# A change to a kernel

A Trainium2 kernel in Tile for eight cores. Each change is traced through the code before it is run; then its result is given, and at the end why.

## The inputs

From the reference program:

~~~python
kernel_name = 'mk_cond_seq_d2_seqx_r4_deab61'
~~~

The reference program's inputs, by name, type and shape, before any split over the cores:

~~~text
x: bfloat16 [128, 64, 288]
cond_1152: bfloat16 [128, 288]
L0_cond_w_mod: bfloat16 [288, 1728]
L0_cond_b_mod: bfloat16 [1728]
L0_cond_w_qkv: bfloat16 [288, 864]
L0_cond_b_qkv: bfloat16 [864]
L0_cond_g_q: bfloat16 [18]
L0_cond_g_k: bfloat16 [18]
L0_cond_w_proj: bfloat16 [288, 288]
L0_cond_b_proj: bfloat16 [288]
L0_cond_w1: bfloat16 [288, 1152]
L0_cond_b1: bfloat16 [1152]
L0_cond_w2: bfloat16 [1152, 288]
L0_cond_b2: bfloat16 [288]
L1_cond_W_qkv: bfloat16 [288, 864]
L1_cond_b_qkv: bfloat16 [864]
L1_cond_W_proj: bfloat16 [288, 288]
L1_cond_b_proj: bfloat16 [288]
L1_cond_W_fc1: bfloat16 [288, 1152]
L1_cond_b_fc1: bfloat16 [1152]
L1_cond_W_fc2: bfloat16 [1152, 288]
L1_cond_b_fc2: bfloat16 [288]
L1_cond_W_ada: bfloat16 [288, 1728]
L1_cond_b_ada: bfloat16 [1728]
~~~

## The kernel

This version passes the check below.

~~~python
import contextlib
import heapq
import numpy as np
import ml_dtypes
import concourse.bass as bass
import concourse.tile as tile
from concourse import mybir
BF = mybir.dt.bfloat16
F32 = mybir.dt.float32
ACT = mybir.ActivationFunctionType
ALU = mybir.AluOpType
AX = mybir.AxisListType
NT = 8
H = 288
EPS = 1e-6
EXPSET = "natural_log_exp_and_others"
GELUSET = "gelu_apprx_tanh_and_others"
HOP = 0.13
MLP_LAG = 3.0
def input_shard_spec():
    ax = ("core_a", "core_b", "hbm")
    return {"x": (ax, None, None), "cond_1152": (ax, None)}
class Tok:
    def __init__(self, pool):
        self.pool, self.idx, self.left = pool, None, 0
    def __call__(self):
        return self.pool.bufs[self.idx]
class Pool:
    def __init__(self, bufs):
        self.bufs, self.free = bufs, list(range(len(bufs)))
    def tok(self):
        return Tok(self)
class Op:
    __slots__ = ("eng", "dur", "lat", "fn", "deps", "toks", "alloc", "tab", "prio", "seq", "end", "ndep", "succ",
                 "rt", "nbytes", "grp")
class Sched:
    def __init__(self):
        self.ops, self.lastw, self.readers = [], {}, {}
    def add(self, eng, dur, fn, r=(), w=(), tab=None, prio=0.0, nbytes=0, grp=None):
        o = Op()
        o.eng, o.dur, o.fn, o.tab, o.prio, o.seq = eng, dur, fn, tab, prio, len(self.ops)
        o.nbytes, o.grp = nbytes, grp
        o.lat = HOP
        o.deps, o.toks, o.alloc, o.succ, o.end = set(), [], [], [], None
        for key in list(r) + list(w):
            if isinstance(key, Tok):
                if key not in o.toks:
                    o.toks.append(key)
                    if key.left == 0:
                        o.alloc.append(key)
                    key.left += 1
        for key in r:
            if key in self.lastw:
                o.deps.add(self.lastw[key])
            self.readers.setdefault(key, []).append(o)
        for key in w:
            if key in self.lastw:
                o.deps.add(self.lastw[key])
            for p in self.readers.get(key, ()):
                if p is not o:
                    o.deps.add(p)
            self.lastw[key], self.readers[key] = o, []
        self.ops.append(o)
        return o
    def run(self):
        for o in self.ops:
            o.ndep = len(o.deps)
            o.rt = 0.0
            for d in o.deps:
                d.succ.append(o)
        engs = sorted({o.eng for o in self.ops})
        ready = {e: [] for e in engs}
        free_at = {e: 0.0 for e in engs}
        pend = []
        events = [0.0]
        for o in self.ops:
            if o.ndep == 0:
                heapq.heappush(pend, (0.0, o.seq, o))
        table, dmafree, frees, left = "E", 0.0, [], len(self.ops)
        gelu_left = {}
        for o in self.ops:
            if o.grp is not None:
                gelu_left[o.grp] = gelu_left.get(o.grp, 0) + 1
        cur = None
        order, now = [], 0.0
        while left:
            while pend and pend[0][0] <= now + 1e-9:
                o = heapq.heappop(pend)[2]
                ready[o.eng].append(o)
            while frees and frees[0][0] <= now + 1e-9:
                k = heapq.heappop(frees)[2]
                k.pool.free.append(k.idx)
            prog = False
            for e in engs:
                if free_at[e] > now + 1e-9 or not ready[e]:
                    continue
                best = None
                for o in ready[e]:
                    need = {}
                    for k in o.alloc:
                        need[k.pool] = need.get(k.pool, 0) + 1
                    if any(len(p.free) < n for p, n in need.items()):
                        continue
                    key = o.prio
                    if o.tab and o.tab != table:
                        if o.tab == "E" and cur is not None and gelu_left.get(cur, 0) > 0:
                            key += 2.0
                            if now - o.rt < 4.0:
                                continue
                        elif now - o.rt < 0.8:
                            continue
                        else:
                            key += 0.5
                    if best is None or (key, o.seq) < best[0]:
                        best = ((key, o.seq), o)
                if best is None:
                    continue
                o = best[1]
                ready[e].remove(o)
                start = now
                if o.tab and o.tab != table:
                    table = o.tab
                    start += 1.3
                    order.append(table)
                if o.grp is not None:
                    cur = o.grp
                    gelu_left[cur] -= 1
                for k in o.alloc:
                    k.idx = k.pool.free.pop(0)
                order.append(o)
                fin = start + o.dur
                free_at[e] = fin
                if o.nbytes:
                    dmafree = max(dmafree, fin + 0.9) + o.nbytes / 330e3
                    fin = dmafree + 1.0
                o.end = fin
                heapq.heappush(events, free_at[e])
                for k in o.toks:
                    k.left -= 1
                    if k.left == 0:
                        heapq.heappush(frees, (fin + HOP, len(order) * 8 + o.toks.index(k), k))
                        heapq.heappush(events, fin + HOP)
                for s in o.succ:
                    s.ndep -= 1
                    s.rt = max(s.rt, fin + o.lat)
                    if s.ndep == 0:
                        heapq.heappush(pend, (s.rt, s.seq, s))
                        heapq.heappush(events, s.rt)
                        if s.tab:
                            for dt in (0.8, 4.0):
                                heapq.heappush(events, s.rt + dt)
                left -= 1
                prog = True
            if not prog:
                while events and events[0] <= now + 1e-9:
                    heapq.heappop(events)
                if not events:
                    raise RuntimeError("schedule deadlock: " + str([(o.eng, o.seq, o.prio) for e in engs for o in ready[e]]))
                now = heapq.heappop(events)
        self.total = max(o.end for o in self.ops)
        return order
def kernel(tc, ins, outs):
    nc = tc.nc
    PE, V, A, G, SP = nc.tensor, nc.vector, nc.scalar, nc.gpsimd, nc.sync
    ident_d = nc.inline_tensor(np.eye(128, dtype=ml_dtypes.bfloat16), name="ident_c")
    oh_d = nc.inline_tensor(np.repeat(np.eye(16, dtype=ml_dtypes.bfloat16), 64, axis=1), name="onehot_c")
    def lay(L, names):
        return {k: ins[f"L{L}_cond_{n}"] for k, n in zip(
            ("w_mod", "b_mod", "w_qkv", "b_qkv", "w_proj", "b_proj", "w1", "b1", "w2", "b2"), names)}
    D = [lay(0, ("w_mod", "b_mod", "w_qkv", "b_qkv", "w_proj", "b_proj", "w1", "b1", "w2", "b2")),
         lay(1, ("W_ada", "b_ada", "W_qkv", "b_qkv", "W_proj", "b_proj", "W_fc1", "b_fc1", "W_fc2", "b_fc2"))]
    NQ = [864, 1312]
    def tmm(n): return max(n * 0.000513, 0.03) + 0.002
    def tv(n): return (64 + n) / 960.0
    def ta(n): return (100 + n) / 1200.0
    def tg(n): return 0.1 + n * 0.0021
    sc = Sched()
    add = sc.add
    with contextlib.ExitStack() as es:
        cst = es.enter_context(tc.tile_pool(name="cst", bufs=1))
        dr = es.enter_context(tc.tile_pool(name="dr", bufs=1, space=bass.MemoryType.DRAM))
        ps = es.enter_context(tc.tile_pool(name="ps", bufs=1, space=bass.MemoryType.PSUM))
        es.enter_context(tc.manual_schedule())
        def mkpool(name, shape, dt, n):
            return Pool([cst.tile(shape, dt, name=f"{name}{i}") for i in range(n)])
        S = ps.tile([128, 4, 512], F32, name="S")
        pmm = Pool([ps.tile([128, 512], F32, name=f"mm{i}") for i in range(4)])
        pS1, pS2 = Pool([S]), Pool([S])
        ident = cst.tile([128, 128], BF, name="ident")
        x_sb = cst.tile([128, NT, H], BF, name="x_sb")
        xo = cst.tile([128, NT, H], BF, name="xo")
        cT = cst.tile([97, 3, 16], BF, name="cT")
        zT = [cst.tile([112, 3, NT, 128], BF, name=f"zT{i}") for i in range(2)]
        ones0 = cst.tile([128, 128], BF, name="ones0")
        gcol = cst.tile([128, 2], BF, name="gcol")
        gk = cst.tile([128, 1], F32, name="gk")
        mhalf = cst.tile([128, 1], F32, name="mhalf")
        sT = cst.tile([97, 3, 16], BF, name="sT")
        sil = cst.tile([96, 3, 16], F32, name="sil")
        wmod = cst.tile([97, 3, 1728], BF, name="wmod")
        stg = cst.tile([112, 3, 864], BF, name="stg")
        W = [dict(qkv=cst.tile([112, 3, NQ[L]], BF, name=f"wqkv{L}"),
                  proj=cst.tile([97, 3, H], BF, name=f"wproj{L}"),
                  w1=cst.tile([112, 3, 1152], BF, name=f"w1{L}"),
                  w2=cst.tile([128, 9, H], BF, name=f"w2{L}"),
                  b2=cst.tile([128, H], BF, name=f"b2{L}")) for L in range(2)]
        scX = [[cst.tile([96, 3, 16, 64], BF, name=f"scx{L}{i}") for i in range(2)] for L in range(2)]
        gt = [cst.tile([128, NT, 576], BF, name=f"gt{L}") for L in range(2)]
        gd = [dr.tile([16, 576], BF, name=f"gd{L}") for L in range(2)]
        p_s6 = mkpool("s6", [128, 6], F32, 4)
        p_mv = mkpool("mv", [128, 2], F32, 6)
        p_rs = mkpool("rs", [128, 1], F32, 6)
        p_z = mkpool("z", [128, H], BF, 4)
        p_qk = mkpool("qk", [128, 2, H], F32, 3)
        p_sq = mkpool("sq", [128, 2, H], BF, 2)
        p_ss = mkpool("ss", [128, 32], F32, 3)
        p_qn = mkpool("qn", [128, 2, 16, 32], BF, 3)
        p_vv = mkpool("vv", [128, 16, 19], BF, 5)
        p_oT = mkpool("oT", [97, 3, 128], BF, 3)
        p_q = mkpool("qT", [128, 4, 128], BF, 4)
        p_k = mkpool("kT", [128, 4, 128], BF, 4)
        p_m = mkpool("m", [128, 16], BF, 3)
        p_mT = mkpool("mT", [16, 128], BF, 3)
        p_at = mkpool("at", [128, 4, 4, 64], BF, 3)
        p_rc = mkpool("rc", [128, 16], F32, 3)
        p_on = mkpool("on", [128, H], BF, 3)
        p_rt = mkpool("rt", [128, H], BF, 3)
        p_hT = mkpool("hT", [128, 9, 256], BF, 3)
        p_gs = mkpool("gs", [16, 576], BF, 1)
        p_scs = mkpool("scs", [96, 3, 16], BF, 2)
        p_sh = mkpool("sh", [96, 3, 112], BF, 2)
        p_wsm = mkpool("wsm", [112, 32], F32, 2)
        p_ev = mkpool("every", [128, 8, 2 * H], BF, 2)
        A.preload_act_table_set(EXPSET)
        def dma(q, out, in_, w, nbytes, r=(), prio=-50.0):
            eng = {"SP": SP, "ACT": A}[q]
            add(q, 0.56 if q == "SP" else 0.1, lambda: eng.dma_start(out=out, in_=in_), r=r, w=w, nbytes=nbytes, prio=prio)
        def load_mod(L, q, prio):
            for k in range(3):
                dma(q, wmod[0:96, k, :], D[L]["w_mod"][96 * k:96 * k + 96, :], [("wmod", k)], 96 * 3456, prio=prio)
            dma(q, wmod[96:97, 2, :], D[L]["b_mod"][:].unsqueeze(0), [("wmod", 3)], 3456, prio=prio)
        def load_rest(L, q, prio):
            w, d = W[L], D[L]
            dma(q, w["proj"][0:96, :, :], d["w_proj"][:, :].rearrange("(k f) n -> f k n", k=3), [("proj", L)], 170000, prio=prio)
            dma(q, w["proj"][96:97, 2, :], d["b_proj"][:].unsqueeze(0), [("projb", L)], 600, prio=prio)
            dma(q, w["w1"][0:96, :, :], d["w1"][:, :].rearrange("(k f) n -> f k n", k=3), [("w1", L)], 663000, prio=prio)
            dma(q, w["w1"][96:112, 2, :], d["b1"][:].partition_broadcast(16), [("w1b", L)], 40000, prio=prio)
            dma(q, w["w2"][:, :, :], d["w2"][:, :].rearrange("(k f) n -> f k n", k=9), [("w2", L)], 663000, prio=prio)
            dma(q, w["b2"][0:1, :], d["b2"][:].unsqueeze(0), [("b2", L)], 600, prio=prio)
        for k in range(3):
            dma("ACT", cT[0:96, k, :], ins["cond_1152"][:, 96 * k:96 * k + 96].rearrange("b f -> f b"), [("cT", k)], 10000, prio=-60)
        load_mod(0, "SP", -59)
        xv = ins["x"][:].rearrange("(t b) n d -> (b n) t d", b=2)
        dma("ACT", x_sb[:, 0:2, :], xv[:, 0:2, :], [("x", 0), ("x", 1)], 147000, prio=-58)
        dma("ACT", ident[:], ident_d[:], ["ident"], 32768, prio=-57)
        dma("ACT", W[0]["qkv"][0:96, :, :], D[0]["w_qkv"][:, :].rearrange("(k f) n -> f k n", k=3), [("wq0", k) for k in range(3)], 498000, prio=-57)
        dma("ACT", W[0]["qkv"][96:112, 2, :], D[0]["b_qkv"][:].partition_broadcast(16), [("wq0", 3)], 28000, prio=-57)
        dma("SP", x_sb[:, 2:8, :], xv[:, 2:8, :], [("x", t) for t in range(2, 8)], 442000, prio=-55)
        for i in range(2):
            dma("ACT", zT[i][96:112, 2, :, :], oh_d[:].rearrange("b (t p) -> b t p", t=NT), [("oh", i)], 32768, prio=-56)
        add("DVE", 0.1, lambda: V.memset(gcol[:], 1.0), w=["gcol"], prio=-60)
        for j in range(4):
            for ci, nm in enumerate(("L0_cond_g_q", "L0_cond_g_k")):
                dma("SP", gcol[32 * j:32 * j + 18, ci:ci + 1], ins[nm][:].unsqueeze(1), [("gcol", j, ci)], 100, r=["gcol"], prio=-54)
        add("DVE", 0.1, lambda: V.tensor_tensor(gk[:], gcol[:, 0:1], gcol[:, 1:2], ALU.mult),
            r=[("gcol", j, ci) for j in range(4) for ci in range(2)], w=["gk"], prio=-20)
        for L in range(2):
            add("Pool", 0.3, lambda L=L: G.memset(W[L]["b2"][:], 0.0), w=[("b2", L)], prio=-60)
        load_rest(0, "SP", -50)
        add("Pool", 2.0, lambda: G.memset(W[1]["qkv"][:, 0:2, 0:1024], 0.0), w=[("wq1", 0), ("wq1", 1)], prio=-30)
        add("Pool", 1.0, lambda: G.memset(W[1]["qkv"][:, 2, 0:1024], 0.0), w=[("wq1", 2)], prio=-30)
        dma("SP", stg[0:96, :, :], D[1]["w_qkv"][:, :].rearrange("(k f) n -> f k n", k=3), ["stg"], 498000, prio=-45)
        dma("SP", stg[96:112, 2, :], D[1]["b_qkv"][:].partition_broadcast(16), ["stgb"], 28000, prio=-45)
        for k in range(3):
            rr = 112 if k == 2 else 96
            def f(k=k, rr=rr):
                G.tensor_copy(W[1]["qkv"][0:rr, k, 0:1024].rearrange("f (h e) -> f h e", e=32)[:, :, 0:18],
                              stg[0:rr, k, 0:576].rearrange("f (h e) -> f h e", e=18))
            add("Pool", 1.3, f, r=["stg", "stgb"], w=[("wq1", k)], prio=4.0)
            def f(k=k, rr=rr):
                G.tensor_copy(W[1]["qkv"][0:rr, k, 1024:1312], stg[0:rr, k, 576:864])
            add("Pool", 0.7, f, r=["stg", "stgb"], w=[("wq1v", k)], prio=4.0)
        add("DVE", 0.1, lambda: V.memset(W[1]["qkv"][96:112, 2, 512 + 18:1024:32], 1.0), w=[("wq1", 2)], prio=4.0)
        def zero_ones():
            V.memset(ones0[:], 0.0)
            V.memset(ones0[0:1, :], 1.0)
            V.memset(mhalf[:], -0.5)
            V.memset(sT[96:97, :, :], 1.0)
        add("DVE", 0.4, zero_ones, w=["ones0", "mhalf", "sT1"], prio=-60)
        for i in range(3):
            def f(i=i):
                G.memset(p_qn.bufs[i][:], 0.0)
                G.memset(p_qn.bufs[i][:, 1, :, 18:19], 1.0)
            add("Pool", 1.2, f, w=["init_qn"], prio=-59)
        for i in range(5):
            add("Pool", 0.2, lambda i=i: G.memset(p_vv.bufs[i][:, :, 18:19], 1.0), w=["init_vv"], prio=-58)
        for i in range(3):
            add("Pool", 0.2, lambda i=i: G.memset(p_oT.bufs[i][96:97, 2, :], 1.0), w=["init_oT"], prio=-58)
        for i in range(2):
            add("Pool", 0.4, lambda i=i: G.memset(p_sh.bufs[i][:], 0.0), w=["init_sh"], prio=-59)
        cks = [("cT", k) for k in range(3)]
        add("ACT", 0.15, lambda: A.activation(sil[:], cT[0:96], ACT.Exp, scale=-1.0), r=cks, w=["sil"], tab="E", prio=-40)
        add("DVE", 0.12, lambda: V.tensor_scalar(sil[:], sil[:], 1.0, None, ALU.add), w=["sil"], prio=-40)
        add("DVE", 0.12, lambda: V.reciprocal(sil[:], sil[:]), w=["sil"], prio=-40)
        add("DVE", 0.12, lambda: V.tensor_tensor(sT[0:96], cT[0:96], sil[:], ALU.mult), r=cks + ["sil", "sT1"], w=["sT"], prio=-40)
        w0 = W[0]["qkv"]
        for k in range(3):
            r = 112 if k == 2 else 96
            v4 = w0[0:r, k, 0:576].rearrange("f (h e) -> f h e", e=18)
            sm = p_wsm.tok()
            rk = [("wq0", k)] + ([("wq0", 3)] if k == 2 else [])
            add("DVE", tv(576), lambda r=r, v4=v4, sm=sm: V.tensor_reduce(sm()[0:r], v4, axis=AX.X, op=ALU.add), r=rk, w=[sm], prio=-35)
            add("DVE", 0.1, lambda r=r, sm=sm: V.tensor_scalar(sm()[0:r], sm()[0:r], 1.0 / 18.0, None, ALU.mult), w=[sm], prio=-35)
            add("DVE", tv(576), lambda r=r, v4=v4, sm=sm: V.tensor_tensor(
                v4, v4, sm()[0:r].unsqueeze(2).to_broadcast([r, 32, 18]), ALU.subtract), r=[sm], w=rk, prio=-35)
        def emit_mod(L, prio):
            w = W[L]
            wm = [("wmod", k) for k in range(4)]
            for i in range(2):
                pt = pmm.tok()
                def f(pt=pt, i=i):
                    p = pt()[0:96, 0:96].rearrange("p (v c b) -> p v c b", v=2, c=3)
                    for v in range(2):
                        vec = 3 * i + v
                        for c in range(3):
                            for k in range(3):
                                r = 97 if k == 2 else 96
                                PE.matmul(p[:, v, c, :], wmod[0:r, k, vec * H + 96 * c: vec * H + 96 * c + 96],
                                          sT[0:r, k, :], start=(k == 0), stop=(k == 2))
                add("PE", 18 * 0.05, f, r=wm + ["sT"], w=[pt], prio=prio + i)
                scs, sh = p_scs.tok(), p_sh.tok()
                add("DVE", 0.12, lambda pt=pt, scs=scs: V.tensor_scalar(
                    scs()[:], pt()[0:96, 48:96].rearrange("p (c b) -> p c b", c=3), 1.0, None, ALU.add), r=[pt], w=[scs], prio=prio + i)
                add("DVE", 0.12, lambda pt=pt, sh=sh: V.tensor_copy(
                    sh()[:, :, 96:112], pt()[0:96, 0:48].rearrange("p (c b) -> p c b", c=3)), r=[pt, "init_sh"], w=[sh], prio=prio + i)
                eng, ee = ("DVE", V) if L == 0 and i == 0 else ("Pool", G)
                for k in range(3):
                    add(eng, 1.1 if eng == "DVE" else 1.9, lambda scs=scs, i=i, k=k, ee=ee: ee.tensor_copy(
                        scX[L][i][:, k], scs()[:, k].unsqueeze(2).to_broadcast([96, 16, 64])), r=[scs], w=[("scx", L, i)], prio=prio + i)
                wt = w["qkv"] if i == 0 else w["w1"]
                if i == 0:
                    chunks = [(0, 432), (432, 432)] if L == 0 else [(0, 512), (512, 512), (1024, 288)]
                    rk = [(f"wq{L}", k) for k in range(4)] + [("wq1v", k) for k in range(3)]
                else:
                    chunks = [(0, 384), (384, 384), (768, 384)]
                    rk = [("w1", L), ("w1b", L)]
                for ci, (c0, n) in enumerate(chunks):
                    p2 = pmm.tok()
                    def f(p2=p2, sh=sh, c0=c0, n=n, wt=wt):
                        for k in range(3):
                            PE.matmul(p2()[0:112, 0:n], sh()[:, k, :], wt[0:96, k, c0:c0 + n], start=(k == 0), stop=(k == 2))
                    add("PE", 3 * tmm(n), f, r=[sh] + rk, w=[p2], prio=prio + i)
                    add("DVE", tv(n), lambda p2=p2, c0=c0, n=n, wt=wt: V.tensor_tensor(
                        wt[96:112, 2, c0:c0 + n], p2()[96:112, 0:n], wt[96:112, 2, c0:c0 + n], ALU.add),
                        r=[p2], w=[("wrow", L, i, ci)], prio=prio + i)
            gs = p_gs.tok()
            for i, vec in enumerate((2, 5)):
                pg = pmm.tok()
                def f(pg=pg, vec=vec):
                    for k in range(3):
                        r = 97 if k == 2 else 96
                        PE.matmul(pg()[0:16, 0:H], sT[0:r, k, :], wmod[0:r, k, vec * H:vec * H + H], start=(k == 0), stop=(k == 2))
                add("PE", 3 * tmm(H), f, r=wm + ["sT"], w=[pg], prio=prio)
                add("ACT", ta(H), lambda pg=pg, i=i, gs=gs: A.copy(gs()[:, i * H:(i + 1) * H], pg()[0:16, 0:H]), r=[pg], w=[gs], prio=prio)
            add("SP", 0.56, lambda gs=gs: SP.dma_start(out=gd[L][:], in_=gs()[:]), r=[gs], w=[("gd", L)], nbytes=20000, prio=prio)
            for b in range(2):
                src = gd[L][:].rearrange("(t b) n -> b t n", b=2)[b]
                dma("SP", gt[L][64 * b:64 * b + 64, :, :], src.partition_broadcast(64), [("gt", L, b)], 590000, r=[("gd", L)], prio=prio)
        def ln(L, i, t, prio):
            xs = x_sb[:, t, :]
            s6, mv, rs, z, tz = p_s6.tok(), p_mv.tok(), p_rs.tok(), p_z.tok(), pmm.tok()
            add("DVE", 0.37, lambda: V.bn_stats(s6()[:], xs), r=[("x", t)], w=[s6], prio=prio)
            add("DVE", 0.08, lambda: V.bn_aggr(mv()[:], s6()[:]), r=[s6], w=[mv], prio=prio)
            add("Pool", 0.18, lambda: G.tensor_scalar(rs()[:], mv()[:, 1:2], EPS, None, ALU.add), r=[mv], w=[rs], prio=prio)
            add("Pool", 0.5, lambda: G.tensor_tensor(rs()[:], rs()[:], mhalf[:], ALU.pow), r=["mhalf"], w=[rs], prio=prio)
            add("DVE", 0.27, lambda: V.tensor_scalar(z()[:], xs, mv()[:, 0:1], rs()[:], ALU.subtract, ALU.mult),
                r=[("x", t), mv, rs], w=[z], prio=prio)
            def f():
                o = tz()[:].bitcast(BF)
                for k in range(3):
                    PE.transpose(o[0:96, 128 * k:128 * k + 128], z()[:, 96 * k:96 * k + 96], ident[:])
            add("PE", 0.2, f, r=[z, "ident"], w=[tz], prio=prio)
            add("DVE", 0.27, lambda: V.tensor_tensor(
                zT[i][0:96, :, t, :], tz()[:].bitcast(BF)[0:96, 0:384].rearrange("p (k n) -> p k n", k=3),
                scX[L][i][:].rearrange("f k (t b) n -> f k t (b n)", b=2)[:, :, t, :], ALU.mult),
                r=[tz, ("scx", L, i), ("oh", i)], w=[("zT", i, t)], prio=prio)
        def attn(L, t):
            prio = 8.0 * L + t
            ln(L, 0, t, prio)
            z, w = zT[0], W[L]["qkv"]
            rr = lambda k: 112 if k == 2 else 96
            zk = [("zT", 0, t)] + [("wrow", L, 0, c) for c in range(2 + L)] + [(f"wq{L}", k) for k in range(3)]
            voff = 576 if L == 0 else 1024
            q, kk, vv = p_q.tok(), p_k.tok(), p_vv.tok()
            if L == 0:
                qk, sq, ss, qn, tq = p_qk.tok(), p_sq.tok(), p_ss.tok(), p_qn.tok(), pmm.tok()
                for g in range(2):
                    p = pmm.tok()
                    def f(p=p, g=g):
                        for k in range(3):
                            PE.matmul(p()[:, 0:H], z[0:rr(k), k, t, :], w[0:rr(k), k, g * H:(g + 1) * H], start=(k == 0), stop=(k == 2))
                    add("PE", 3 * tmm(H), f, r=zk, w=[p], prio=prio)
                    add("ACT", ta(H), lambda p=p, g=g: A.copy(qk()[:, g, :], p()[:, 0:H]), r=[p], w=[qk, (qk, g)], prio=prio)
                add("Pool", 1.35, lambda: G.tensor_tensor(sq()[:], qk()[:], qk()[:], ALU.mult), r=[qk], w=[sq], prio=prio)
                add("DVE", tv(576), lambda: V.tensor_reduce(
                    ss()[:], sq()[:].rearrange("p g (h e) -> p (g h) e", e=18), axis=AX.X, op=ALU.add), r=[sq], w=[ss], prio=prio)
                add("ACT", 0.12, lambda: A.activation(ss()[:], ss()[:], ACT.Ln, scale=1.0 / 18.0, bias=EPS), w=[ss], tab="E", prio=prio)
                add("ACT", 0.12, lambda: A.activation(ss()[:], ss()[:], ACT.Exp, scale=-0.5), w=[ss], tab="E", prio=prio)
                add("DVE", tv(576), lambda: V.tensor_tensor(
                    qn()[:].rearrange("p g h e -> p (g h) e")[:, :, 0:18], qk()[:].rearrange("p g (h e) -> p (g h) e", e=18),
                    ss()[:].unsqueeze(2).to_broadcast([128, 32, 18]), ALU.mult), r=[qk, ss, "init_qn"], w=[qn], prio=prio)
                def f():
                    o = tq()[:].bitcast(BF)
                    for c in range(8):
                        PE.transpose(o[:, c * 128:(c + 1) * 128], qn()[:].rearrange("p g h e -> p (g h e)")[:, c * 128:(c + 1) * 128], ident[:])
                add("PE", 0.53, f, r=[qn], w=[tq], prio=prio)
                add("ACT", ta(512), lambda: A.copy(q()[:].rearrange("p c n -> p (c n)"), tq()[:].bitcast(BF)[:, 0:512]), r=[tq], w=[q], prio=prio)
                add("DVE", 0.33, lambda: V.tensor_scalar(
                    kk()[:].rearrange("p c n -> p (c n)"), tq()[:].bitcast(BF)[:, 512:1024], gk[:], None, ALU.mult), r=[tq, "gk"], w=[kk], prio=prio)
            else:
                for g in range(2):
                    p, dst = pmm.tok(), (q, kk)[g]
                    def f(p=p, g=g):
                        for c in range(4):
                            for k in range(3):
                                c0 = g * 512 + c * 128
                                PE.matmul(p()[:, 128 * c:128 * c + 128], w[0:rr(k), k, c0:c0 + 128], z[0:rr(k), k, t, :], start=(k == 0), stop=(k == 2))
                    add("PE", 12 * tmm(128), f, r=zk, w=[p], prio=prio)
                    add("ACT", ta(512), lambda p=p, dst=dst: A.copy(dst()[:].rearrange("p c n -> p (c n)"), p()[:]), r=[p], w=[dst], prio=prio)
            pv = pmm.tok()
            def f():
                for k in range(3):
                    PE.matmul(pv()[:, 0:H], z[0:rr(k), k, t, :], w[0:rr(k), k, voff:voff + H], start=(k == 0), stop=(k == 2))
            add("PE", 3 * tmm(H), f, r=zk, w=[pv], prio=prio)
            add("ACT", ta(H), lambda: A.copy(vv()[:, :, 0:18], pv()[:, 0:H].rearrange("p (h e) -> p h e", e=18)), r=[pv, "init_vv"], w=[vv], prio=prio)
            S1, m, tm, mT = pS1.tok(), p_m.tok(), pmm.tok(), p_mT.tok()
            def f():
                for c in range(4):
                    for b in range(2):
                        for j in range(4):
                            PE.matmul(S[64 * b:64 * b + 64, j, 64 * c:64 * c + 64],
                                      q()[32 * j:32 * j + 18, c, 64 * b:64 * b + 64],
                                      kk()[32 * j:32 * j + 18, c, 64 * b:64 * b + 64], start=True, stop=True)
            add("PE", 0.5, f, r=[q, kk], w=[S1], prio=prio)
            add("DVE", 1.13, lambda: V.tensor_reduce(
                m()[:].rearrange("p (c j) -> p j c", j=4), S[:, :, 0:256].rearrange("p j (c k) -> p j c k", k=64),
                axis=AX.X, op=ALU.max, negate=True), r=[S1], w=[m], prio=prio)
            add("PE", 0.07, lambda: PE.transpose(tm()[:].bitcast(BF)[0:16, 0:128], m()[:], ident[:]), r=[m], w=[tm], prio=prio)
            add("DVE", 0.13, lambda: V.tensor_copy(mT()[:], tm()[:].bitcast(BF)[0:16, 0:128]), r=[tm], w=[mT], prio=prio)
            for c in range(4):
                add("SP", 0.56, lambda c=c: SP.dma_start(out=q()[18:128:32, c, :], in_=mT()[4 * c:4 * c + 4, :]),
                    r=[mT, q], w=[("qm", L, t, c)], nbytes=1024, prio=prio)
            S2, at, po = pS2.tok(), p_at.tok(), pmm.tok()
            def f():
                for c in range(4):
                    for b in range(2):
                        for j in range(4):
                            PE.matmul(S[64 * b:64 * b + 64, j, 256 + 64 * c:256 + 64 * c + 64],
                                      kk()[32 * j:32 * j + 19, c, 64 * b:64 * b + 64],
                                      q()[32 * j:32 * j + 19, c, 64 * b:64 * b + 64], start=True, stop=True)
            add("PE", 0.5, f, r=[q, kk] + [("qm", L, t, c) for c in range(4)], w=[S2], prio=prio)
            add("ACT", ta(1024), lambda: A.activation(at()[:].rearrange("p j c q -> p j (c q)"), S[:, :, 256:512], ACT.Exp,
                                                      scale=float(18 ** -0.5)), r=[S2], w=[at], tab="E", prio=prio)
            def f():
                o = po()[:, 0:304].rearrange("p (h e) -> p h e", e=19)
                for h in range(16):
                    for b in range(2):
                        PE.matmul(o[64 * b:64 * b + 64, h, :], at()[64 * b:64 * b + 64, h % 4, h // 4, :],
                                  vv()[64 * b:64 * b + 64, h, :], start=True, stop=True)
            add("PE", 0.65, f, r=[at, vv], w=[po], prio=prio)
            rc, on, tp, oT, pp = p_rc.tok(), p_on.tok(), pmm.tok(), p_oT.tok(), pmm.tok()
            add("DVE", 0.09, lambda: V.reciprocal(rc()[:], po()[:, 18:304:19]), r=[po], w=[rc], prio=prio)
            add("DVE", tv(H), lambda: V.tensor_tensor(
                on()[:].rearrange("p (h e) -> p h e", e=18), po()[:, 0:304].rearrange("p (h e) -> p h e", e=19)[:, :, 0:18],
                rc()[:].unsqueeze(2).to_broadcast([128, 16, 18]), ALU.mult), r=[po, rc], w=[on], prio=prio)
            def f():
                o = tp()[:].bitcast(BF)
                for k in range(3):
                    PE.transpose(o[0:96, 128 * k:128 * k + 128], on()[:, 96 * k:96 * k + 96], ident[:])
            add("PE", 0.2, f, r=[on], w=[tp], prio=prio)
            add("ACT", ta(384), lambda: A.copy(oT()[0:96].rearrange("p k n -> p (k n)"), tp()[:].bitcast(BF)[0:96, 0:384]),
                r=[tp, "init_oT"], w=[oT], prio=prio)
            def f():
                for k in range(3):
                    r = 97 if k == 2 else 96
                    PE.matmul(pp()[:, 0:H], oT()[0:r, k, :], W[L]["proj"][0:r, k, :], start=(k == 0), stop=(k == 2))
            add("PE", 3 * tmm(H), f, r=[oT, ("proj", L), ("projb", L)], w=[pp], prio=prio)
            resid(L, t, pp, 0, x_sb, prio)
            ln(L, 1, t, prio + 0.5)
        def resid(L, t, pp, i, dst, prio):
            rt = p_rt.tok()
            add("DVE", tv(H), lambda: V.tensor_tensor(rt()[:], pp()[:, 0:H], gt[L][:, t, i * H:(i + 1) * H], ALU.mult),
                r=[pp, ("gt", L, 0), ("gt", L, 1)], w=[rt], prio=prio)
            add("Pool", 0.7, lambda: G.tensor_tensor(dst[:, t, :], x_sb[:, t, :], rt()[:], ALU.add), r=[rt], w=[("x", t)], prio=prio)
        def mlp(L, pr):
            prio = 8.0 * L + 2 * pr + 1 + MLP_LAG
            hT = p_hT.tok()
            wk = [("zT", 1, 2 * pr), ("zT", 1, 2 * pr + 1)] + [("wrow", L, 1, c) for c in range(3)]
            for c0 in range(0, 9, 2):
                cs = list(range(c0, min(9, c0 + 2)))
                p = pmm.tok()
                def f(cs=cs, p=p):
                    for ci, c in enumerate(cs):
                        for k in range(3):
                            r = 112 if k == 2 else 96
                            PE.matmul(p()[:, 256 * ci:256 * ci + 256], W[L]["w1"][0:r, k, 128 * c:128 * c + 128],
                                      zT[1][0:r, k, 2 * pr:2 * pr + 2, :], start=(k == 0), stop=(k == 2))
                add("PE", 3 * len(cs) * tmm(256), f, r=wk, w=[p], prio=prio)
                add("ACT", ta(256 * len(cs)), lambda cs=cs, p=p: A.activation(
                    hT()[:, cs[0]:cs[-1] + 1, :].rearrange("p c n -> p (c n)"), p()[:, 0:256 * len(cs)], ACT.Gelu_apprx_tanh),
                    r=[p], w=[hT, (hT, c0)], tab="G", prio=prio, grp=(L, pr))
            for tl in range(2):
                t, p = 2 * pr + tl, pmm.tok()
                def f(tl=tl, p=p):
                    for c in range(9):
                        PE.matmul(p()[:, 0:H], hT()[:, c, 128 * tl:128 * tl + 128], W[L]["w2"][:, c, :], start=(c == 0), stop=False)
                    PE.matmul(p()[:, 0:H], ones0[:], W[L]["b2"][:], start=False, stop=True)
                add("PE", 10 * tmm(H), f, r=[hT, ("w2", L), ("b2", L), "ones0"], w=[p], prio=prio)
                resid(L, t, p, 1, x_sb if L == 0 else xo, prio)
        ov = outs[0][:].rearrange("(r t b) n d -> r (b n) t d", r=8, t=NT)
        def gather(pr):
            ev = p_ev.tok()
            prio = 30.0 + pr
            def f():
                e = ev()
                with tc.collective(replica_groups=[list(range(8))], shared_outs=[e[:]], sems=1) as cc:
                    (recv,) = cc.sems
                    cc.remote_dma_broadcast_einops(e[:], xo[:, 2 * pr:2 * pr + 2, :].rearrange("p t d -> p (t d)"),
                                                   remote_sem=recv, repeat="R p f -> S p R f")
                    cc.wait_inc(recv, 16, acquire=[e[:]])
            add("Pool", 5.0, f, r=[("x", 2 * pr), ("x", 2 * pr + 1)], w=[ev], prio=prio)
            for r in range(8):
                add("SP", 0.56, lambda r=r: SP.dma_start(
                    out=ov[r][:, 2 * pr:2 * pr + 2, :], in_=ev()[:, r, :].rearrange("p (t d) -> p t d", t=2)),
                    r=[ev], w=[("out", pr, r)], nbytes=147000, prio=prio)
        emit_mod(0, -30.0)
        for t in range(NT):
            attn(0, t)
        load_mod(1, "SP", -10.0)
        load_rest(1, "SP", -9.0)
        emit_mod(1, 3.0)
        for pr in range(4):
            mlp(0, pr)
        for t in range(NT):
            attn(1, t)
        for pr in range(4):
            mlp(1, pr)
        for pr in range(4):
            gather(pr)
        for o in sc.run():
            if isinstance(o, str):
                A.preload_act_table_set(EXPSET if o == "E" else GELUSET)
            else:
                o.fn()
        print("MODEL", sc.total)
~~~

## The check

Each version is built for the chip and then run in the instruction-level simulator with its race detector on. The run must end, and the outputs must be finite and agree with the reference within bounds. A version can fail by a data race, a semaphore race, a deadlock, NaN or inf, wrong values, a read of memory that it has not written, or a refusal by the build. The simulator fills memory that was never written with NaN and refuses most reads of bytes that still belong to an earlier tile. Tile gives a tile its slot at its first write; tiles of one tag take their slots in the order in which the code first writes them, while other ready work may be reordered; a deadlock over slots is found when the kernel is built.

## Change 1, to the kernel above

~~~diff
--- before.py
+++ after.py
@@ -189,14 +189,16 @@
         ident = cst.tile([128, 128], BF, name="ident")
         x_sb = cst.tile([128, NT, H], BF, name="x_sb")
         xo = cst.tile([128, NT, H], BF, name="xo")
-        cT = cst.tile([97, 3, 16], BF, name="cT")
+        c16 = cst.tile([16, H], BF, name="c16")
         zT = [cst.tile([112, 3, NT, 128], BF, name=f"zT{i}") for i in range(2)]
         ones0 = cst.tile([128, 128], BF, name="ones0")
-        gcol = cst.tile([128, 2], BF, name="gcol")
+        grow = cst.tile([1, 2, 4, 32], BF, name="grow")
+        gcol = cst.tile([128, 2], F32, name="gcol")
         gk = cst.tile([128, 1], F32, name="gk")
         mhalf = cst.tile([128, 1], F32, name="mhalf")
         sT = cst.tile([97, 3, 16], BF, name="sT")
-        sil = cst.tile([96, 3, 16], F32, name="sil")
+        sil = cst.tile([16, H], F32, name="sil")
+        sc16 = cst.tile([16, H], BF, name="sc16")
         wmod = cst.tile([97, 3, 1728], BF, name="wmod")
         stg = cst.tile([112, 3, 864], BF, name="stg")
         W = [dict(qkv=cst.tile([112, 3, NQ[L]], BF, name=f"wqkv{L}"),
@@ -235,10 +237,12 @@
         def dma(q, out, in_, w, nbytes, r=(), prio=-50.0):
             eng = {"SP": SP, "ACT": A}[q]
             add(q, 0.56 if q == "SP" else 0.1, lambda: eng.dma_start(out=out, in_=in_), r=r, w=w, nbytes=nbytes, prio=prio)
-        def load_mod(L, q, prio):
-            for k in range(3):
-                dma(q, wmod[0:96, k, :], D[L]["w_mod"][96 * k:96 * k + 96, :], [("wmod", k)], 96 * 3456, prio=prio)
-            dma(q, wmod[96:97, 2, :], D[L]["b_mod"][:].unsqueeze(0), [("wmod", 3)], 3456, prio=prio)
+        def load_mod(L, q, prio, halves):
+            for hf in halves:
+                c0, c1 = ((0, 576), (576, 1728))[hf]
+                dma(q, wmod[0:96, :, c0:c1], D[L]["w_mod"][:, c0:c1].rearrange("(k f) n -> f k n", k=3), [("wmod", hf)],
+                    288 * 2 * (c1 - c0), prio=prio)
+                dma(q, wmod[96:97, 2, c0:c1], D[L]["b_mod"][c0:c1].unsqueeze(0), [("wmodb", hf)], 3456, prio=prio)
         def load_rest(L, q, prio):
             w, d = W[L], D[L]
             dma(q, w["proj"][0:96, :, :], d["w_proj"][:, :].rearrange("(k f) n -> f k n", k=3), [("proj", L)], 170000, prio=prio)
@@ -247,23 +251,33 @@
             dma(q, w["w1"][96:112, 2, :], d["b1"][:].partition_broadcast(16), [("w1b", L)], 40000, prio=prio)
             dma(q, w["w2"][:, :, :], d["w2"][:, :].rearrange("(k f) n -> f k n", k=9), [("w2", L)], 663000, prio=prio)
             dma(q, w["b2"][0:1, :], d["b2"][:].unsqueeze(0), [("b2", L)], 600, prio=prio)
-        for k in range(3):
-            dma("ACT", cT[0:96, k, :], ins["cond_1152"][:, 96 * k:96 * k + 96].rearrange("b f -> f b"), [("cT", k)], 10000, prio=-60)
-        load_mod(0, "SP", -59)
+        def zero_ones():
+            V.memset(ones0[:], 0.0)
+            V.memset(ones0[0:1, :], 1.0)
+            V.memset(mhalf[:], -0.5)
+            V.memset(sT[96:97, :, :], 1.0)
+        add("DVE", 0.4, zero_ones, w=["ones0", "mhalf", "sT1"], prio=-60)
         xv = ins["x"][:].rearrange("(t b) n d -> (b n) t d", b=2)
-        dma("ACT", x_sb[:, 0:2, :], xv[:, 0:2, :], [("x", 0), ("x", 1)], 147000, prio=-58)
-        dma("ACT", ident[:], ident_d[:], ["ident"], 32768, prio=-57)
-        dma("ACT", W[0]["qkv"][0:96, :, :], D[0]["w_qkv"][:, :].rearrange("(k f) n -> f k n", k=3), [("wq0", k) for k in range(3)], 498000, prio=-57)
-        dma("ACT", W[0]["qkv"][96:112, 2, :], D[0]["b_qkv"][:].partition_broadcast(16), [("wq0", 3)], 28000, prio=-57)
-        dma("SP", x_sb[:, 2:8, :], xv[:, 2:8, :], [("x", t) for t in range(2, 8)], 442000, prio=-55)
+        dma("ACT", c16[:], ins["cond_1152"][:, :], ["c16"], 10000, prio=-79)
+        dma("ACT", ident[:], ident_d[:], ["ident"], 60000, prio=-78)
+        dma("SP", x_sb[:, 0:2, :], xv[:, 0:2, :], [("x", 0), ("x", 1)], 147000, prio=-78)
+        load_mod(0, "SP", -77, (0,))
+        dma("ACT", W[0]["qkv"][0:96, :, :], D[0]["w_qkv"][:, :].rearrange("(k f) n -> f k n", k=3), [("wq0", k) for k in range(3)], 498000, prio=-77)
+        dma("ACT", W[0]["qkv"][96:112, 2, :], D[0]["b_qkv"][:].partition_broadcast(16), [("wq0", 3)], 28000, prio=-76)
         for i in range(2):
-            dma("ACT", zT[i][96:112, 2, :, :], oh_d[:].rearrange("b (t p) -> b t p", t=NT), [("oh", i)], 32768, prio=-56)
-        add("DVE", 0.1, lambda: V.memset(gcol[:], 1.0), w=["gcol"], prio=-60)
-        for j in range(4):
-            for ci, nm in enumerate(("L0_cond_g_q", "L0_cond_g_k")):
-                dma("SP", gcol[32 * j:32 * j + 18, ci:ci + 1], ins[nm][:].unsqueeze(1), [("gcol", j, ci)], 100, r=["gcol"], prio=-54)
-        add("DVE", 0.1, lambda: V.tensor_tensor(gk[:], gcol[:, 0:1], gcol[:, 1:2], ALU.mult),
-            r=[("gcol", j, ci) for j in range(4) for ci in range(2)], w=["gk"], prio=-20)
+            dma("SP", zT[i][96:112, 2, :, :], oh_d[:].rearrange("b (t p) -> b t p", t=NT), [("oh", i)], 32768, prio=-75)
+        dma("SP", x_sb[:, 2:8, :], xv[:, 2:8, :], [("x", t) for t in range(2, 8)], 442000, prio=-74)
+        load_mod(0, "SP", -73, (1,))
+        add("Pool", 0.1, lambda: G.memset(grow[:], 1.0), w=["grow"], prio=-90)
+        for ci, nm in enumerate(("L0_cond_g_q", "L0_cond_g_k")):
+            dma("SP", grow[:, ci, :, 0:18], ins[nm][:].partition_broadcast(4).unsqueeze(0), [("grow", ci)], 100, r=["grow"], prio=-72)
+        gp = pmm.tok()
+        def f():
+            for ci in range(2):
+                PE.matmul(gp()[:, ci:ci + 1], grow[:, ci, :, :].rearrange("o j e -> o (j e)"), ones0[0:1, 0:1], start=True, stop=True)
+        add("PE", 0.1, f, r=[("grow", 0), ("grow", 1), "ones0"], w=[gp], prio=-20)
+        add("DVE", 0.1, lambda: V.tensor_copy(gcol[:], gp()[:, 0:2]), r=[gp], w=["gcol"], prio=-20)
+        add("DVE", 0.1, lambda: V.tensor_tensor(gk[:], gcol[:, 0:1], gcol[:, 1:2], ALU.mult), r=["gcol"], w=["gk"], prio=-20)
         for L in range(2):
             add("Pool", 0.3, lambda L=L: G.memset(W[L]["b2"][:], 0.0), w=[("b2", L)], prio=-60)
         load_rest(0, "SP", -50)
@@ -281,12 +295,6 @@
                 G.tensor_copy(W[1]["qkv"][0:rr, k, 1024:1312], stg[0:rr, k, 576:864])
             add("Pool", 0.7, f, r=["stg", "stgb"], w=[("wq1v", k)], prio=4.0)
         add("DVE", 0.1, lambda: V.memset(W[1]["qkv"][96:112, 2, 512 + 18:1024:32], 1.0), w=[("wq1", 2)], prio=4.0)
-        def zero_ones():
-            V.memset(ones0[:], 0.0)
-            V.memset(ones0[0:1, :], 1.0)
-            V.memset(mhalf[:], -0.5)
-            V.memset(sT[96:97, :, :], 1.0)
-        add("DVE", 0.4, zero_ones, w=["ones0", "mhalf", "sT1"], prio=-60)
         for i in range(3):
             def f(i=i):
                 G.memset(p_qn.bufs[i][:], 0.0)
@@ -298,11 +306,18 @@
             add("Pool", 0.2, lambda i=i: G.memset(p_oT.bufs[i][96:97, 2, :], 1.0), w=["init_oT"], prio=-58)
         for i in range(2):
             add("Pool", 0.4, lambda i=i: G.memset(p_sh.bufs[i][:], 0.0), w=["init_sh"], prio=-59)
-        cks = [("cT", k) for k in range(3)]
-        add("ACT", 0.15, lambda: A.activation(sil[:], cT[0:96], ACT.Exp, scale=-1.0), r=cks, w=["sil"], tab="E", prio=-40)
-        add("DVE", 0.12, lambda: V.tensor_scalar(sil[:], sil[:], 1.0, None, ALU.add), w=["sil"], prio=-40)
-        add("DVE", 0.12, lambda: V.reciprocal(sil[:], sil[:]), w=["sil"], prio=-40)
-        add("DVE", 0.12, lambda: V.tensor_tensor(sT[0:96], cT[0:96], sil[:], ALU.mult), r=cks + ["sil", "sT1"], w=["sT"], prio=-40)
+        add("ACT", 0.3, lambda: A.activation(sil[:], c16[:], ACT.Exp, scale=-1.0), r=["c16"], w=["sil"], tab="E", prio=-70)
+        add("DVE", 0.36, lambda: V.tensor_scalar(sil[:], sil[:], 1.0, None, ALU.add), w=["sil"], prio=-70)
+        add("DVE", 0.36, lambda: V.reciprocal(sil[:], sil[:]), w=["sil"], prio=-70)
+        add("DVE", 0.36, lambda: V.tensor_tensor(sc16[:], c16[:], sil[:], ALU.mult), r=["c16", "sil"], w=["sc16"], prio=-70)
+        tc_ = pmm.tok()
+        def f():
+            o = tc_()[:].bitcast(BF)
+            for k in range(3):
+                PE.transpose(o[0:96, 16 * k:16 * k + 16], sc16[:, 96 * k:96 * k + 96], ident[0:16, 0:16])
+        add("PE", 0.2, f, r=["sc16", "ident"], w=[tc_], prio=-70)
+        add("DVE", 0.1, lambda: V.tensor_copy(sT[0:96], tc_()[:].bitcast(BF)[0:96, 0:48].rearrange("p (k b) -> p k b", k=3)),
+            r=[tc_, "sT1"], w=["sT"], prio=-70)
         w0 = W[0]["qkv"]
         for k in range(3):
             r = 112 if k == 2 else 96
@@ -310,12 +325,15 @@
             sm = p_wsm.tok()
             rk = [("wq0", k)] + ([("wq0", 3)] if k == 2 else [])
             add("DVE", tv(576), lambda r=r, v4=v4, sm=sm: V.tensor_reduce(sm()[0:r], v4, axis=AX.X, op=ALU.add), r=rk, w=[sm], prio=-35)
-            add("DVE", 0.1, lambda r=r, sm=sm: V.tensor_scalar(sm()[0:r], sm()[0:r], 1.0 / 18.0, None, ALU.mult), w=[sm], prio=-35)
-            add("DVE", tv(576), lambda r=r, v4=v4, sm=sm: V.tensor_tensor(
-                v4, v4, sm()[0:r].unsqueeze(2).to_broadcast([r, 32, 18]), ALU.subtract), r=[sm], w=rk, prio=-35)
+            if k == 1:
+                add("Pool", 0.18, lambda r=r, sm=sm: G.tensor_scalar(sm()[0:r], sm()[0:r], 1.0 / 18.0, None, ALU.mult), w=[sm], prio=-35)
+                add("Pool", 1.2, lambda r=r, v4=v4, sm=sm: G.tensor_tensor(
+                    v4, v4, sm()[0:r].unsqueeze(2).to_broadcast([r, 32, 18]), ALU.subtract), r=[sm], w=rk, prio=-35)
+            else:
+                add("DVE", tv(576), lambda r=r, v4=v4, sm=sm: V.scalar_tensor_tensor(
+                    v4, sm()[0:r].unsqueeze(2).to_broadcast([r, 32, 18]), -1.0 / 18.0, v4, ALU.mult, ALU.add), r=[sm], w=rk, prio=-35)
         def emit_mod(L, prio):
             w = W[L]
-            wm = [("wmod", k) for k in range(4)]
             for i in range(2):
                 pt = pmm.tok()
                 def f(pt=pt, i=i):
@@ -327,20 +345,25 @@
                                 r = 97 if k == 2 else 96
                                 PE.matmul(p[:, v, c, :], wmod[0:r, k, vec * H + 96 * c: vec * H + 96 * c + 96],
                                           sT[0:r, k, :], start=(k == 0), stop=(k == 2))
-                add("PE", 18 * 0.05, f, r=wm + ["sT"], w=[pt], prio=prio + i)
+                add("PE", 18 * 0.05, f, r=[("wmod", i), ("wmodb", i), "sT"], w=[pt], prio=prio + 20 * i if L == 0 else prio + i)
                 scs, sh = p_scs.tok(), p_sh.tok()
                 add("DVE", 0.12, lambda pt=pt, scs=scs: V.tensor_scalar(
-                    scs()[:], pt()[0:96, 48:96].rearrange("p (c b) -> p c b", c=3), 1.0, None, ALU.add), r=[pt], w=[scs], prio=prio + i)
+                    scs()[:], pt()[0:96, 48:96].rearrange("p (c b) -> p c b", c=3), 1.0, None, ALU.add), r=[pt], w=[scs], prio=prio + 20 * i if L == 0 else prio + i)
                 add("DVE", 0.12, lambda pt=pt, sh=sh: V.tensor_copy(
-                    sh()[:, :, 96:112], pt()[0:96, 0:48].rearrange("p (c b) -> p c b", c=3)), r=[pt, "init_sh"], w=[sh], prio=prio + i)
-                eng, ee = ("DVE", V) if L == 0 and i == 0 else ("Pool", G)
+                    sh()[:, :, 96:112], pt()[0:96, 0:48].rearrange("p (c b) -> p c b", c=3)), r=[pt, "init_sh"], w=[sh], prio=prio + 20 * i if L == 0 else prio + i)
                 for k in range(3):
-                    add(eng, 1.1 if eng == "DVE" else 1.9, lambda scs=scs, i=i, k=k, ee=ee: ee.tensor_copy(
-                        scX[L][i][:, k], scs()[:, k].unsqueeze(2).to_broadcast([96, 16, 64])), r=[scs], w=[("scx", L, i)], prio=prio + i)
+                    eng = ("DVE", "DVE", "ACT")[k] if L == 0 and i == 0 else "Pool"
+                    def f(scs=scs, i=i, k=k, eng=eng):
+                        src = scs()[:, k].unsqueeze(2).to_broadcast([96, 16, 64])
+                        if eng == "ACT":
+                            A.copy(scX[L][i][:, k], src)
+                        else:
+                            (V if eng == "DVE" else G).tensor_copy(scX[L][i][:, k], src)
+                    add(eng, {"DVE": 0.61, "ACT": 0.95, "Pool": 0.98}[eng], f, r=[scs], w=[("scx", L, i, k)], prio=prio + 20 * i if L == 0 else prio + i)
                 wt = w["qkv"] if i == 0 else w["w1"]
                 if i == 0:
                     chunks = [(0, 432), (432, 432)] if L == 0 else [(0, 512), (512, 512), (1024, 288)]
-                    rk = [(f"wq{L}", k) for k in range(4)] + [("wq1v", k) for k in range(3)]
+                    rk = [(f"wq{L}", k) for k in range(4)] + ([("wq1v", k) for k in range(3)] if L else [])
                 else:
                     chunks = [(0, 384), (384, 384), (768, 384)]
                     rk = [("w1", L), ("w1b", L)]
@@ -349,10 +372,10 @@
                     def f(p2=p2, sh=sh, c0=c0, n=n, wt=wt):
                         for k in range(3):
                             PE.matmul(p2()[0:112, 0:n], sh()[:, k, :], wt[0:96, k, c0:c0 + n], start=(k == 0), stop=(k == 2))
-                    add("PE", 3 * tmm(n), f, r=[sh] + rk, w=[p2], prio=prio + i)
+                    add("PE", 3 * tmm(n), f, r=[sh] + rk, w=[p2], prio=prio + 20 * i if L == 0 else prio + i)
                     add("DVE", tv(n), lambda p2=p2, c0=c0, n=n, wt=wt: V.tensor_tensor(
                         wt[96:112, 2, c0:c0 + n], p2()[96:112, 0:n], wt[96:112, 2, c0:c0 + n], ALU.add),
-                        r=[p2], w=[("wrow", L, i, ci)], prio=prio + i)
+                        r=[p2], w=[("wrow", L, i, ci)], prio=prio + 20 * i if L == 0 else prio + i)
             gs = p_gs.tok()
             for i, vec in enumerate((2, 5)):
                 pg = pmm.tok()
@@ -360,7 +383,7 @@
                     for k in range(3):
                         r = 97 if k == 2 else 96
                         PE.matmul(pg()[0:16, 0:H], sT[0:r, k, :], wmod[0:r, k, vec * H:vec * H + H], start=(k == 0), stop=(k == 2))
-                add("PE", 3 * tmm(H), f, r=wm + ["sT"], w=[pg], prio=prio)
+                add("PE", 3 * tmm(H), f, r=[("wmod", 0), ("wmodb", 0), ("wmod", 1), ("wmodb", 1), "sT"], w=[pg], prio=prio)
                 add("ACT", ta(H), lambda pg=pg, i=i, gs=gs: A.copy(gs()[:, i * H:(i + 1) * H], pg()[0:16, 0:H]), r=[pg], w=[gs], prio=prio)
             add("SP", 0.56, lambda gs=gs: SP.dma_start(out=gd[L][:], in_=gs()[:]), r=[gs], w=[("gd", L)], nbytes=20000, prio=prio)
             for b in range(2):
@@ -383,7 +406,7 @@
             add("DVE", 0.27, lambda: V.tensor_tensor(
                 zT[i][0:96, :, t, :], tz()[:].bitcast(BF)[0:96, 0:384].rearrange("p (k n) -> p k n", k=3),
                 scX[L][i][:].rearrange("f k (t b) n -> f k t (b n)", b=2)[:, :, t, :], ALU.mult),
-                r=[tz, ("scx", L, i), ("oh", i)], w=[("zT", i, t)], prio=prio)
+                r=[tz, ("oh", i)] + [("scx", L, i, k) for k in range(3)], w=[("zT", i, t)], prio=prio)
         def attn(L, t):
             prio = 8.0 * L + t
             ln(L, 0, t, prio)
@@ -536,7 +559,7 @@
         emit_mod(0, -30.0)
         for t in range(NT):
             attn(0, t)
-        load_mod(1, "SP", -10.0)
+        load_mod(1, "SP", -10.0, (0, 1))
         load_rest(1, "SP", -9.0)
         emit_mod(1, 3.0)
         for pr in range(4):
~~~

### Trace

**Step 1. The hunks in order.**
- Tiles: `cT` goes. `c16` [16,288] BF, `grow` [1,2,4,32] BF and `sc16` [16,288] BF arrive. `gcol` becomes F32 and `sil` becomes [16,288] F32.
- `load_mod` splits by column halves 0:576 and 576:1728, with keys `("wmod",hf)` and `("wmodb",hf)`.
- `zero_ones` moves earlier. The first loads are reordered between SP and ACT. The gain vectors go through `grow`, a PE matmul into `gp` (a `pmm` bank), then `gcol` and `gk`.
- SiLU is computed in row layout, and three PE transposes into `tc_` (`pmm`) give `sT`.
- Mean removal of `wq0`: k=1 on Pool, k=0 and 2 by `scalar_tensor_tensor`.
- `emit_mod`: new read keys, new priorities for L=0, scX copies over DVE, ACT and Pool, keys `("scx",L,i,k)`, and `wq1v` dropped from `rk` for L=0.
- `ln` reads the three scx keys. `load_mod(1, ..., (0, 1))`.

**Step 2. What carries the order.** The kernel is under `manual_schedule`. `Sched.run` picks the program order, and Tile derives the semaphores from that order. A missing key in `r` or `w` can therefore emit a reader before its writer. A key read before any `add` writes it gives no dependency, because `add` tests `if key in self.lastw`. For a key to make its reader wait, it must be written earlier in code order.

**Step 3. `ones0`, `mhalf`, `sT1`.** `zero_ones` is added before the `gp` matmul, which reads "ones0", and before the `sT` copy, which reads "sT1". Both dependencies exist. Had it stayed in its old place, the `gp` read would have had no writer.

**Step 4. Gain columns.** Pool sets all of `grow` to 1.0 under "grow". Each DMA has `r=["grow"]` and writes `grow[:, ci, :, 0:18]`, shape [1,4,18]. The source is [18], broadcast to [4,18], then unsqueezed to [1,4,18]. Shapes match.

The matmul reads `("grow",0)`, `("grow",1)` and "ones0". Its lhsT is [1,128], its rhs is [1,1] holding 1.0 (row 0 of `ones0`), and its output is [128,1] at column `ci`. Partition 32j+e receives g[e] for e<18 and 1.0 above.

Does partition 32j+18 keep 1.0, which the max row of `kk` needs? Entries 18 to 31 stay at the memset value, so `gk` is 1 there.

Both matmuls have `start=True` in one bank. The Trainium skill's PSUM page says the flag clears bits and not data, so column 0 survives column 1's start. `gcol` F32 is copied from PSUM by DVE, which may read it. `gk` waits on "gcol".

**Step 5. SiLU.** `c16` is loaded from [16,288]. ACT Exp writes `sil`; DVE adds 1, takes the reciprocal, and multiplies into `sc16`. The keys chain through "sil" and "sc16".

For k=0, input [16,96] with identity [16,16] gives `o[0:96, 0:16]`; k=2 gives `o[0:96, 32:48]`. Offsets are 0, 32 and 64 bytes, with even unit-step runs, so the paired 2-byte transpose writes land in place. The copy reads `[0:96, 0:48]` as (k b), the layout of `sT[0:96]`, exactly what was written. "sT" is written after "sT1". Does anything still read `cT`? Its four uses were the removed loads and SiLU lines. The rounding point, one bf16 product, is as before.

**Step 6. Halves of `wmod`.** For i=0, vec is 0 and 1, columns 0 to 575: half 0. For i=1, vec is 3 and 4, columns 864 to 1439: half 1. Gates use 2 and 5, columns 576 to 863 and 1440 to 1727: half 1. Every read key covers its columns. For the L=1 reload, `load_mod(1)` is added after `emit_mod(0)`, so the writes to `("wmod",hf)` depend on all readers. The bias row has the same protection through `("wmodb",hf)`.

**Step 7. Mean removal.** k=0 computes sm·(−1/18) + v4, equal to v4 − sm/18, if the argument order is out, in0, scalar, in1, op0, op1; the call's two operators and operand placement fit that. Both inputs start at partition 0, so the two-quadrant hazard does not arise. For k=1, Pool scales `sm` and subtracts, SBUF only. All three write `rk`, and `rk` of the i=0 chunks holds wq0 keys 0 to 3, so the shift matmuls follow the subtraction. `attn` reads wq0 0 to 2 plus "wrow".

The dropped `wq1v` keys describe `W[1]`, which L=0 never reads; L=1 keeps them.

**Step 8. scX.** Each k is a separate slice `scX[L][i][:, k]` with its own key, and `ln` lists k=0, 1, 2. ACT copies slice 2 for L=0, i=0 from a step-0 source, in SBUF, at 96 partitions. The closure binds `scs`, `i`, `k` and `eng` as defaults; `L` is the function argument. No late binding changes a value. The precedence of `prio + 20 * i if L == 0 else prio + i` is as intended.

**Step 9. Can the scheduler deadlock on the four `pmm` banks?** `tz` tokens hold a bank until scX is written, and scX needs `pt`, also a `pmm` bank. Four early `tz` would block `pt`. Only x 0 and 1 arrive before wmod half 0; x 2 to 7 is issued after it on SP (−74 against −77). Thus at most two `tz` are held, leaving two banks for `tc_`, then `pt`. Roughly 1.07 MB at 330 KB/µs puts half 0 near 5.5 µs; x 2 to 7 lands over 1 µs later and still needs LN work of about 1.5 µs, so `pt` goes first. `ln(0,1,t)` comes after a whole attention tile, by which time half 1 has long landed. `gp` and `tc_` have consumers that allocate nothing. No cycle appears.

**Step 10. Space.** Old tiles total about 200,250 bytes per partition. Growth is 576 + 576 + 512 + 960 − 96, about 2.5 KB, near 203,000 against about 212,990. Over 9 KB stay free.

**Step 11. Weighing.** The riskiest new access is the `gp` matmul's read of `grow` and `ones0`, closed by `r=[("grow", 0), ("grow", 1), "ones0"]` with all writers added earlier. What is left is the bank supply in step 9, estimated from model times, and the argument order of `scalar_tensor_tensor`. No fault was found; the forecast is a pass.

Verdict before the run: it passes the check (chance of passing: 87 in 100).

### Result

The version passed the check.

## Why change 1 passed

A near version read memory that it had not written, or went out of bounds:

~~~text
concourse.bass_interp.WorkerFailure: Worker process crashed during simulation: 1 (exit code 1), 2 (exit code 1), 3 (exit code 1), 4 (exit code 1), 5 (exit code 1), 6 (exit code 1), 7 (exit code 1), 8 (exit code 1)
Worker 1 raised RuntimeError: Attempt to read data for sbuf tensor one1_117 (id: 14) accessed memory that's uninitialized
(The other workers' errors are in this exception's `raised`, and on stderr.)
~~~

From that version to this one:

~~~diff
--- before.py
+++ after.py
@@ -194,5 +194,4 @@
         ones0 = cst.tile([128, 128], BF, name="ones0")
         grow = cst.tile([1, 2, 4, 32], BF, name="grow")
-        one1 = cst.tile([1, 1], BF, name="one1")
         gcol = cst.tile([128, 2], F32, name="gcol")
         gk = cst.tile([128, 1], F32, name="gk")
@@ -253,4 +252,10 @@
             dma(q, w["w2"][:, :, :], d["w2"][:, :].rearrange("(k f) n -> f k n", k=9), [("w2", L)], 663000, prio=prio)
             dma(q, w["b2"][0:1, :], d["b2"][:].unsqueeze(0), [("b2", L)], 600, prio=prio)
+        def zero_ones():
+            V.memset(ones0[:], 0.0)
+            V.memset(ones0[0:1, :], 1.0)
+            V.memset(mhalf[:], -0.5)
+            V.memset(sT[96:97, :, :], 1.0)
+        add("DVE", 0.4, zero_ones, w=["ones0", "mhalf", "sT1"], prio=-60)
         xv = ins["x"][:].rearrange("(t b) n d -> (b n) t d", b=2)
         dma("ACT", c16[:], ins["cond_1152"][:, :], ["c16"], 10000, prio=-79)
@@ -270,5 +275,5 @@
         def f():
             for ci in range(2):
-                PE.matmul(gp()[:, ci:ci + 1], grow[:, ci, :, :].rearrange("o j e -> o (j e)"), one1[:], start=True, stop=True)
+                PE.matmul(gp()[:, ci:ci + 1], grow[:, ci, :, :].rearrange("o j e -> o (j e)"), ones0[0:1, 0:1], start=True, stop=True)
         add("PE", 0.1, f, r=[("grow", 0), ("grow", 1), "ones0"], w=[gp], prio=-20)
         add("DVE", 0.1, lambda: V.tensor_copy(gcol[:], gp()[:, 0:2]), r=[gp], w=["gcol"], prio=-20)
@@ -291,11 +296,4 @@
             add("Pool", 0.7, f, r=["stg", "stgb"], w=[("wq1v", k)], prio=4.0)
         add("DVE", 0.1, lambda: V.memset(W[1]["qkv"][96:112, 2, 512 + 18:1024:32], 1.0), w=[("wq1", 2)], prio=4.0)
-        def zero_ones():
-            V.memset(ones0[:], 0.0)
-            V.memset(ones0[0:1, :], 1.0)
-            V.memset(mhalf[:], -0.5)
-            V.memset(one1[:], 1.0)
-            V.memset(sT[96:97, :, :], 1.0)
-        add("DVE", 0.4, zero_ones, w=["ones0", "mhalf", "sT1"], prio=-60)
         for i in range(3):
             def f(i=i):
~~~

The change adds a PE read of a constant early in the code: the `gp` matmul takes `ones0[0:1, 0:1]` as its moving operand. `Sched.add` gives a reader a dependency only on an entry already in `lastw`, so a writer must be added before its reader. Here `zero_ones` stands ahead of the matmul, and `r=[("grow", 0), ("grow", 1), "ones0"]` finds it.

The near version had the same key in that list, but added `zero_ones` later, with `V.memset(one1[:], 1.0)` inside it. The matmul then got no dependency through "ones0" and was entered in `readers`. When `zero_ones` was added with `w=["ones0", "mhalf", "sT1"]`, the loop over `self.readers` made it depend on the matmul. The edge was reversed, so priority -60 could not help: the emitted order always put the read before the memset. The message names exactly this tile, `one1_117`, as uninitialized.

The key "ones0" stood for `one1` too, as one function wrote both, so the missing piece was the place of the add, not the name. Moving it cures the order; using `ones0` only removes a tile. The deciding rule comes from the code of `add`; the message confirms it. The old-place order with `ones0` as operand was not run.

On a chip. No chip run of this version is shown, and a pass in the simulator leaves that open.

The trace in hindsight. The forecast was right. Step 3 decided it: it ties the `gp` read of "ones0" to the earlier add of `zero_ones` and says the old place would leave the read without a writer. It stops short of the stronger fact, that the later add would then wait for the matmul.

Step 5 is loose in "Its four uses": the tile `cT` was used on three lines, the DMA, the Exp and the multiply, and the count is four only with the key list `cks`. All four lines are removed, so its conclusion holds.

Step 7 left the argument order of `scalar_tensor_tensor` open, and step 9 estimated the bank supply from model times; the pass settles both for the simulator. No step rested on left-out lines.

To carry over. When a change makes an early instruction read a constant in a hand-kept dependency list, check that the writer is added before the reader: in this `add`, a writer added later is made to wait for that reader.
